# A change to a kernel

A Trainium2 kernel in raw Bass. Each change is traced through the code before it is run; then its result is given, and at the end why.

## The inputs

From the reference program:

~~~python
kernel_name = 'mk_macaron_d1_jaxref_r8_4761d8'
_drawn_inputs = setup_inputs
def setup_inputs(seed: int=0):
    np.random.seed(seed)
    _w = jnp.asarray
    def _L0_attn_setup():
        import jax, jax.numpy as jnp
        import numpy as np
        B, S, D = (2, 256, 256)
        H = 16
        HD = D // H
        key = jax.random.key(seed)
        ks = jax.random.split(key, 6)
        s = 1.0 / np.sqrt(D)
        return {'inputs': jax.random.normal(ks[0], (B, S, D), dtype=jnp.float32), 'w_q': jax.random.normal(ks[1], (D, D), dtype=jnp.float32) * s, 'w_k': jax.random.normal(ks[2], (D, D), dtype=jnp.float32) * s, 'w_v': jax.random.normal(ks[3], (D, D), dtype=jnp.float32) * s, 'w_o': jax.random.normal(ks[4], (D, D), dtype=jnp.float32) * s, 'b_o': jax.random.normal(ks[5], (D,), dtype=jnp.float32) * 0.02}
    _L0_attn_in = _L0_attn_setup()
    def _L0_ffn_setup():
        import jax, jax.numpy as jnp
        import numpy as np
        NUM_EXPERTS = 8
        TOP_K = 2
        key = jax.random.key(seed)
        ks = jax.random.split(key, 5)
        B, L, D, H = (2, 256, 256, 512)
        return {'layer_input': jax.random.normal(ks[0], (B, L, D), jnp.float32), 'router_weight': jax.random.normal(ks[1], (NUM_EXPERTS, D), jnp.float32) * 0.02, 'w_in': jax.random.normal(ks[2], (NUM_EXPERTS, 2 * H, D), jnp.float32) * 0.02, 'w_out': jax.random.normal(ks[3], (NUM_EXPERTS, D, H), jnp.float32) * 0.02, 'bias': jax.random.normal(ks[4], (D,), jnp.float32) * 0.02}
    _L0_ffn_in = _L0_ffn_setup()
    _d = {'L0_attn_inputs': _L0_attn_in['inputs'], 'L0_attn_w_q': _L0_attn_in['w_q'], 'L0_attn_w_k': _L0_attn_in['w_k'], 'L0_attn_w_v': _L0_attn_in['w_v'], 'L0_attn_w_o': _L0_attn_in['w_o'], 'L0_attn_b_o': _L0_attn_in['b_o'], 'L0_ffn_router_weight': _L0_ffn_in['router_weight'], 'L0_ffn_w_in': _L0_ffn_in['w_in'], 'L0_ffn_w_out': _L0_ffn_in['w_out'], 'L0_ffn_bias': _L0_ffn_in['bias']}
    _x0 = _d['L0_attn_inputs']
    _d['L0_attn_inputs'] = jax.random.normal(jax.random.fold_in(jax.random.key(seed), 1), (4, 256, 256), dtype=_x0.dtype)
    del _x0
    return _d
def setup_inputs(seed=0):
    import zlib
    import numpy as np
    out = dict(_drawn_inputs(seed))
    spreads = {}
    factors = {'L0_attn_b_o': 2.732,
     'L0_ffn_router_weight': 3.912,
     'L0_ffn_w_in': 3.387,
     'L0_ffn_w_out': 3.394}
    for name, (base, spread) in spreads.items():
        noise = np.random.default_rng([zlib.crc32(name.encode()), seed]).standard_normal(out[name].shape)
        drawn = base * np.exp(spread * noise) if base else spread * noise
        out[name] = jnp.asarray(drawn.astype(out[name].dtype))
    for name, factor in factors.items():
        out[name] = (out[name] * factor).astype(out[name].dtype)
    return out
~~~

## The kernel

This version passes the check below. Parts that the changes do not touch are left out, as marked.

~~~python
from contextlib import ExitStack
import numpy as np
import concourse.bass as bass
from concourse import mybir
ALU = mybir.AluOpType
ACT = mybir.ActivationFunctionType
F32 = mybir.dt.float32
F16 = mybir.dt.float16
BF16 = mybir.dt.bfloat16
I32 = mybir.dt.int32
U32 = mybir.dt.uint32
F32R = mybir.dt.float32r
AX_X = mybir.AxisListType.X
P = 128
BATCH, SEQ, D = 4, 256, 256
T = BATCH * SEQ
TILES = T // P
DK = D // P
E, TOPK, H = 8, 2, 512
HK = H // P
HEADS, HD = 16, 16
HPC = P // HD
HPAIRS = HEADS // 2
# ... lines 24 to 32 stand in the diff
SCATTERED = BLOCKS - LAST
S_EVEN, S_ODD = (SCATTERED + 1) // 2, SCATTERED // 2
ACC_BANK = (7, 5, 3, 2)
PE_ROWS = (((1, 1), (2, 1), (3, 1), (3, 0)), ((1, 1), (2, 1), (3, 1)))
DVE_ROWS = tuple(tuple((i, k) for i in range(T // P // 2) for k in range(TOPK) if (i, k) not in rows) for rows in PE_ROWS)
# ... lines 38 to 43 left out
AFTER = PEELED + 2 * LOOPED
EARLY = 3
CONSTS = 18
# ... lines 47 to 56 stand in the diff
WARM_LN = (5, 1, 0, 0)
TPAIRS = TILES // 2
EPS = 1e-5
def build(nc, x_in, wq_in, wk_in, wv_in, wo_in, bo_in, wr_in, win_in, wout_in, bias_in, out):
    with ExitStack() as ctx:
        def sb(name, shape, dt=F32):
            return ctx.enter_context(nc.sbuf_tensor(name, shape, dt))
        def sem(name):
            return ctx.enter_context(nc.semaphore(name))
        bank = [ctx.enter_context(nc.psum_tensor(f"bank{i}", [P, 512], F32)) for i in range(8)]
        gate_dram = nc.dram_tensor("gate_scratch", (TOPK * T, 1), F32, kind="Internal").ap()
        xn_dram = nc.dram_tensor("xn_scratch", (T, D), F32, kind="Internal").ap()
        y_dram = nc.dram_tensor("y_scratch", (TOPK * T + BLOCKS * P, D), F32, kind="Internal").ap()
# ... lines 70 to 72 left out
        w_lo = sb("w_lo", [P, E, DK, 2 * H], F32R)
        with ExitStack() as room:
            slot_hot = [room.enter_context(nc.sbuf_tensor(f"slot_hot{k}", [P, TILES, P], F32R)) for k in range(LAST)]
# ... lines 76 to 101 stand in the diff
            gT_lo = room_sb("gT_lo", [P, HK, P], F32R)
            wo_hi = [room_sb(f"wo_hi{u}", [P, HK, D], F32R) for u in range(2)]
            wo_lo = room_sb("wo_lo", [P, HK, D], F32R)
            gated_last = [room_sb(f"gated_last{part}", [P, D], F32R) for part in range(2)]
        with ExitStack() as room:
            gated_before = [room_sb("gated_before0", [P, D], F32R), room_sb("y_place", [P, D]),
                            room_sb("gated_before1", [P, D], F32R)]
        gated_rows = [gated_before[0::2], gated_last]
        arena = sb("arena", [P, 2 * 2 * D + 2 * H + 2 * HK * P + 3 * HK * D + 2 * D])
        def view(base, at, shape, dt=F32, names="abc"):
# ... lines 112 to 120 left out
        xn, at = view(arena, 0, [TILES, D])
        xn_late = view(arena, at, [TILES, D])[0]
        xnT, at = view(arena, at, [DK, T])
# ... lines 124 to 127 left out
        at = 0
# ... lines 129 to 131 left out
        sa, at = view(arena, at, [H])
        g, at = view(arena, at, [H])
# ... lines 134 to 140 left out
        ident_b = sb("ident_b", [P, P], BF16)
        neg_mask = sb("neg_mask", [P, P], BF16)
        before = sb("before", [P, P], F16)
# ... lines 144 to 189 left out
        neg_max = [sb(f"neg_max{u}", [P, 2, 2]) for u in range(2)]
        row_sum = placed[:, :, :, :].rearrange("p k i e -> p (k i e)")\
            .rearrange("p (b q h) -> p b q h", b=BATCH, q=2)
        inv_sum = sb("inv_sum", [P, 2, HEADS])
# ... lines 194 to 196 left out
        attn_w_loaded = sem("attn_w_loaded")
# ... lines 198 to 214 left out
        x_added = sem("x_added")
# ... lines 216 to 248 left out
        gated_lo_ready = sem("gated_lo_ready")
        spread_done = sem("spread_done")
        scattered = [sem(f"scattered{u}") for u in range(2)]
# ... lines 252 to 258 stand in the diff
        qk_ready = sem("qk_ready")
        tail_scored = sem("tail_scored")
        head_scored = sem("head_scored")
        tail_max_done = sem("tail_max_done")
        head_max_done = sem("head_max_done")
# ... lines 264 to 270 stand in the diff
        ctxT_done = sem("ctxT_done")
        ctxT_ready = sem("ctxT_ready")
        o_done = sem("o_done")
# ... lines 274 to 278 left out
        def y_bank(j):
            return 1 if isinstance(j, int) and j == BLOCKS - 1 else 6
# ... lines 281 to 286 stand in the diff
            return ap.unsqueeze(axis).to_broadcast(shape)
        x_rows = x_in.rearrange("b (j p) d -> p (b j) d", p=P)
# ... lines 289 to 293 left out
        def _(sp):
            for i in range(TPAIRS):
                rows = slice(2 * i, 2 * i + 2)
                sp.dma_start(x[:, rows, :], x_rows[:, rows, :]).then_inc(x_loaded[i], 16)
            sp.dma_start(wr[:, :, :], wr_in.rearrange("(k p) e -> p k e", p=P)).then_inc(router_loaded, 16)
            def load_w_out(e):
                sp.dma_start(w_out[:, e, :, :], wout_in[e].rearrange("(k p) n -> p k n", p=P)).then_inc(wout_loaded[e], 16)
            def pass_on_w_out():
# ... lines 302 to 307 stand in the diff
                load_w_in(e)
            load_w_out(0)
            load_w_out(1)
            load_w_in(EARLY)
            for parity in range(2):
                sp.wait_ge(gathered[parity], 16)
            load_w_out(2)
            for e in range(EARLY + 1, E):
                load_w_in(e)
                load_w_out(e - 1)
                sp.wait_ge(win_loaded[e - 1], 16)
            load_w_out(E - 1)
# ... lines 320 to 342 stand in the diff
                        if e == E // 2:
                            sp.wait_ge(gathered[0], 16 * (EVEN + 1))
                            sp.wait_ge(gathered[1], 16 * (ODD + 1))
                        load_w_out(e)
                    pass_on_w_out()
                sp.wait_ge(slots_ready, f + 1)
                sp.dma_start(gate_rows, gate[:, :, :].rearrange("p k i -> p (k i)")).then_inc(gates_stored, 16)
                sp.wait_ge(rows_zeroed, 16 * LAST * (f + 1))
                sp.wait_ge(scattered[0], 16 * S_EVEN * (f + 1))
                sp.wait_ge(scattered[1], 16 * S_ODD * (f + 1))
                for i in range(TPAIRS):
                    for k in range(TOPK):
                        sp.dma_start(y_in[:, 2 * i:2 * i + 2, k, :], y_rows[:, k, 2 * i:2 * i + 2, :])\
# ... lines 356 to 363 stand in the diff
            sp.wait_ge(out_stored, 16 * TPAIRS)
        @block.gpsimd
        def _(pool):
# ... lines 367 to 371 left out
            def iota(t, pattern, base, mult):
# ... lines 373 to 376 left out
            def inverse_root(phase, first=0, pairs=1):
                pool.wait_ge(var_ready, TPAIRS * phase + first + pairs)
                some = slice(2 * first, 2 * (first + pairs))
                pool.tensor_tensor(rstd[:, some], var_eps[:, some], minus_half[:, some], ALU.pow).then_inc(rstd_ready, pairs)
# ... lines 381 to 404 left out
            def add_bias(phase, b, first=0, pairs=TPAIRS):
                pool.wait_ge(xn_ready, TILES * phase + 2 * (first + pairs))
                rows = x[:, 2 * first:2 * (first + pairs), :]
                pool.tensor_tensor(rows, rows, bc(b[:, :], 1, [P, 2 * pairs, D]), ALU.add).then_inc(bias_added, pairs)
# ... lines 409 to 476 left out
        def _(act):
# ... lines 478 to 520 left out
            def copy_y(f, j, u, scatters_before):
# ... lines 522 to 526 left out
                act.activation(y[u][:, :], bank[6][:, 0:D], ACT.Copy).then_inc(y_copied, 1)
# ... lines 528 to 533 left out
            def ffn(f):
# ... lines 535 to 545 left out
                act.activation(e1[:, :], gap[:, :], ACT.Exp).then_inc(e1_ready, 1)
# ... lines 547 to 581 left out
            scale_rows(0)
            act.activation(e1[:, :], gap[:, :], ACT.Exp)
# ... lines 584 to 602 stand in the diff
                reach(act, probsT_done, 2 * (g - 2) + 2)
                for hh in range(2):
                    act.activation(probs[u][:, hh, 1:3, :],
                                   bank[u][:, hh * SEQ:(hh + 1) * SEQ].rearrange("p (k t) -> p k t", k=2), ACT.Exp,
                                   bias=neg_max[u][:, 1, hh:hh + 1],
                                   accum_out=row_sum[:, b, 1, head(p, hh):head(p, hh) + 1]).then_inc(tail_probs_ready, 1)
            def exp_head(g):
# ... lines 610 to 646 stand in the diff
                        copy_context((n - DIVIDE_LAG - 1) // HPAIRS)
                    if n >= QPAIRS + 1:
                        turn_out(2, (n - QPAIRS - 1,))
                turn_out(2, (TPAIRS - 2,))
                copy_context(BATCH - 1)
# ... lines 652 to 655 left out
        def _(dve):
# ... lines 657 to 663 left out
            def measure(phase, i):
# ... lines 665 to 671 left out
                dve.tensor_scalar(var_eps[:, two], mv[:, two, 1], EPS, None, ALU.add).then_inc(var_ready, 1)
            def scale(phase, i):
                to = xn_late if phase == 2 else xn
# ... lines 675 to 684 left out
            def split_low(e):
                for half in range(DK):
                    dve.wait_ge(w_hi_ready, DK * e + half + 1)
                    dve.tensor_tensor(w_lo[:, e, half, :], w_raw[:, e, half, :], w_hi[:, e, half, :].bitcast(F32),
                                      ALU.subtract).then_inc(w_lo_ready, 1)
            def route(f):
                for n, tiles in enumerate((range(TILES - 2), range(TILES - 2, TILES))):
# ... lines 692 to 700 left out
                    both = [P, TOPK, len(tiles), E]
# ... lines 702 to 705 left out
                dve.tensor_tensor(chosen[:, :, :], choice[:, 0, :, :], choice[:, 1, :, :], ALU.add).then_inc(chosen_ready, 1)
                dve.tensor_tensor(gap[:, :], best[:, :, 1], best[:, :, 0], ALU.subtract).then_inc(gap_ready, 1)
                both = [P, TOPK, TILES, E]
                pairs = "p k i e -> p (k i) e"
# ... lines 710 to 814 left out
            def settle(f, i):
# ... lines 816 to 820 left out
                dve.tensor_tensor(two, two, bank[ACC_BANK[i]][:, :], ALU.add).then_inc(x_added, 2)
            def settle_all(f):
                settle(f, 0)
                for i in range(TPAIRS):
                    if f == 0:
                        dve.wait_ge(x_added, 2 * i + 2)
# ... lines 827 to 833 left out
                    if f == 0:
# ... lines 835 to 841 left out
                        dve.tensor_scalar(var_eps[:, two], mv[:, two, 1], EPS, None, ALU.add).then_inc(var_ready, 1)
            def ffn(f):
# ... lines 844 to 850 left out
                first = expert(0)
# ... lines 852 to 879 left out
                settle_all(f)
            normalise(0)
# ... lines 882 to 893 stand in the diff
                reach(dve, tail_probs_ready, 2 * (g - 2) + 2)
                dve.tensor_reduce(neg_max[u][:, 1, :], bank[u][:, :].rearrange("p (h k) -> p h k", h=2),
                                  AX_X, ALU.max, negate=True).then_inc(tail_max_done, 1)
            def max_head(g):
# ... lines 898 to 919 stand in the diff
                rows = x[:, 2 * b:2 * b + 2, :]
                dve.tensor_tensor(rows, rows, bank[7][:, :].rearrange("p (q d) -> p q d", q=2), ALU.add)\
# ... lines 922 to 927 left out
            def sum_up(first, pairs):
                dve.wait_ge(stats_done, first + pairs)
                tiles = slice(2 * first, 2 * (first + pairs))
                for t in range(2 * first, 2 * (first + pairs)):
                    ins = dve.bn_aggr(mv[:, t, :], stats[:, t, :])
                then(ins)
# ... lines 934 to 953 stand in the diff
                        sum_up(0, BATCH - 1)
# ... lines 955 to 960 stand in the diff
            measure_batch(BATCH - 1)
            sum_up(TPAIRS - 1, 1)
            scale(2, TPAIRS - 1)
            ffn(1)
        @block.tensor
        def _(pe):
            def warm(n, into=5):
                for _ in range(n):
                    pe.matmul(bank[into][:, :], ones[:, :], bc(ones[:, :], 1, [P, 512 // P, P]), start=True, stop=True)
            def turn(phase, pairs=range(TPAIRS)):
                source = xn_late if phase == 2 else xn
                for pair in pairs:
# ... lines 973 to 975 left out
                    for k in range(DK):
                        for i in range(2):
                            at = k * 256 + i * P
                            last = pe.transpose(bank[pair % 2][:, at:at + P], source[:, 2 * pair + i, k * P:(k + 1) * P],
                                                ident[:, :])
                    last.then_inc(xnT_in_psum, 1)
            def score_experts(f, pairs):
                source = xnT_late if f else xnT
                for pair in pairs:
                    pe.wait_ge(xnT_ready, 8 * f + pair + 1)
                    for i in (2 * pair, 2 * pair + 1):
                        for k in range(DK):
                            last = pe.matmul(bank[LBANK[pair == TPAIRS - 1]][:, i * E:(i + 1) * E], source[:, k, i * P:(i + 1) * P], wr[:, k, :],
                                             start=(k == 0), stop=(k == DK - 1))
                    if pair >= TPAIRS - 2:
                        last.then_inc(logits_done, 1)
            def route(f):
# ... lines 993 to 1000 left out
                for i in range(TILES):
                    last = pe.matmul(bank[6][:, 0:E], ones[:, :], chosen[:, i, :], start=(i == 0), stop=(i == TILES - 1))
                last.then_inc(ranks_done, 1)
                warm(WARM_RANKS[f])
                pe.wait_ge(hot_ready, f + 1)
                for q in range(PAIRS):
                    last = pe.matmul(bank[7][:, 0:BLOCKS], row_hot[:, q, :], blk_pair[:, q, :], start=(q == 0),
                                     stop=(q == PAIRS - 1))
                last.then_inc(pairs_done, 1)
            def turn_block(f, j, u, gathers):
# ... lines 1011 to 1013 left out
                for k in range(DK):
                    last = pe.transpose(bank[5][:, k * P:(k + 1) * P], xb[u][:, k * P:(k + 1) * P], ident[:, :])
                last.then_inc(xT_in_psum, 1)
            def expert(j):
                return pe.value_load(block_expert[0:1, bass.ds(j, 1)], min_val=0, max_val=E - 1)
            def project(f, j, u, half, e):
# ... lines 1020 to 1025 left out
                for part, (tok, wts) in enumerate(((xT_hi, w_hi), (xT_lo, w_hi), (xT_hi, w_lo))):
# ... lines 1027 to 1032 left out
                    for k in range(DK):
                        last = pe.matmul(bank[2 * half + u][:, :], tok[u][:, k, :],
# ... lines 1035 to 1055 left out
            def spread(f, j):
# ... lines 1057 to 1060 left out
                for i in range(TPAIRS):
                    for t in (2 * i, 2 * i + 1):
                        for part, rows in enumerate(gated_rows[k]):
                            last = pe.matmul(acc(t), slot_hot[k][:, t, :], rows[:, :], start=(k == 0 and part == 0 and t % 2 == 0),
# ... lines 1065 to 1069 left out
            def add_scaled(f):
                for n, (i, k) in enumerate(PE_ROWS[f]):
                    pe.wait_ge(y_scaled, f * len(PE_ROWS[0]) + n + 1)
                    last_of = all(pair != i for pair, _ in PE_ROWS[f][n + 1:])
                    for t in (2 * i, 2 * i + 1):
                        last = pe.matmul(acc(t), ident[:, :], y_in[:, t, k, :], start=False, stop=(last_of and t % 2 == 1),
                                         skip_group_check=True)
                    if last_of:
                        last.then_inc(spread_done, 1)
            def ffn(f):
# ... lines 1080 to 1097 left out
                first = expert(0)
                project(f, 0, 0, 0, first)
                project(f, 0, 0, 1, first)
                second = expert(1)
# ... lines 1102 to 1126 left out
            pe.wait_ge(const_step, IDENT_CONSTS)
            warm(WARM_START)
            ffn(0)
# ... lines 1130 to 1136 stand in the diff
                pe.wait_ge(xnT_ready, TPAIRS + b + 1)
                if kk >= CHUNK_AHEAD and c:
# ... lines 1139 to 1144 stand in the diff
                                         start=(k == 0), stop=(k == DK - 1))
                last.then_inc(qk_done, 1)
# ... lines 1147 to 1201 stand in the diff
                if b < BATCH - 1:
                    pe.wait_ge(qk_ready, min(DK * (b + 2) + 1, CHUNKS))
                else:
                    pe.wait_ge(attn_added, b)
                for c in range(DK):
                    for qt in range(2):
                        heads = ctxv[:, qt, c * HPC:(c + 1) * HPC, :].rearrange("p h d -> p (h d)")
                        last = pe.transpose(bank[7][:, c * SEQ + qt * P:c * SEQ + (qt + 1) * P], heads, ident[:, :])
# ... lines 1210 to 1215 stand in the diff
                                         start=(c == 0), stop=(c == DK - 1))
# ... lines 1217 to 1240 stand in the diff
                        turn_context((n - DIVIDE_LAG - 1) // HPAIRS)
                    if n > DIVIDE_LAG + 1 and (n - DIVIDE_LAG - 2) % HPAIRS == 0:
                        project_out((n - DIVIDE_LAG - 2) // HPAIRS)
                    if n >= QPAIRS + 1:
                        turn(2, (n - QPAIRS - 1,))
                pe.wait_ge(attn_added, BATCH - 1)
# ... lines 1247 to 1281 left out
~~~

## The check

Each version is built for the chip and then run in the instruction-level simulator with its race detector on. The run must end, and the outputs must be finite and agree with the reference within bounds. A version can fail by a data race, a semaphore race, a deadlock, NaN or inf, wrong values, a read of memory that it has not written, or a refusal by the build. The simulator fills memory that was never written with NaN and refuses most reads of bytes that still belong to an earlier tile. The race detector takes semaphore waits and drains, with what follows from them, as order. Queue order serves between TensorE's matmuls and transposes, except in the row-tile case below; on another engine it does not order a compute instruction's write after an earlier compute instruction's read, whatever the distance. It also counts as data races, when nothing orders them, two engines on one PSUM bank and 32-partition quadrant, reads included; two matmuls from different row tiles of one tiling mode into one bank and quadrant; and two Pool instructions in which different Q7 cores both read or both write the same 16 partitions, the cores being counted from each operand's start partition. A wait on an engine's compute instruction covers its earlier compute instructions. Most reads of SBUF or PSUM bytes last written under another tensor's name are refused, padding included.

## Change 1, to the kernel above

~~~diff
--- before.py
+++ after.py
@@ -24,9 +24,9 @@
 CPAIRS = HPC // 2
 CHUNKS = BATCH * DK
 QPAIRS = BATCH * HPAIRS
-GROUP, STACK = P // 2, 3
+GROUP, STACK = P // 2, 4
 GROUP_HEADS = HPC // 2
-HEAD_KEYS = SEQ
+P_SCALE = 2.0 ** 15
 BLOCKS = (TOPK * T + E * (P - 1)) // P
 EVEN, ODD = (BLOCKS + 1) // 2, BLOCKS // 2
 LAST = 2
@@ -47,10 +47,11 @@
 IDENT_CONSTS = 3
 CHUNK_AHEAD = 5
 VBANK = (6, 4, 5, 3)
-HBANK = (2, 6)
+VTILES, VSLOTS = 6, 2
 LBANK = (3, 2)
 TURN_LAG, WEIGH_LAG = 2, 3
-DIVIDE_LAG = HPAIRS - 1 + WEIGH_LAG + 1
+LATE_VALUES = HPAIRS - 1 + WEIGH_LAG
+DIVIDE_LAG = LATE_VALUES + 1
 WARM_START, WARM_RANKS, WARM_PLAN, WARM_TURNED = 12, (11, 18), (6, 6), (4, 4)
 WARM_CONTEXT, WARM_SCORES, WARM_LAST = 4, 7, 3
 WARM_TURN = (5, 3)
@@ -76,26 +77,27 @@
         with ExitStack() as room:
             def room_sb(name, shape, dt=F32):
                 return room.enter_context(nc.sbuf_tensor(name, shape, dt))
-            v = room_sb("v", [P, TILES, HEADS, HD])
+            v = room_sb("v", [P, VTILES, HEADS, 3 * HD], BF16)
             stacks = [None] * DK
             with ExitStack() as inner_room:
                 stacks[0] = [inner_room.enter_context(nc.sbuf_tensor(f"{name}_stack0", [P, GROUP_HEADS, SEQ], F32R))
                              for name in ("q", "k")]
             xnT_late = room_sb("xnT_late", [P, DK, T])
             stacks[1] = [room_sb(f"{name}_stack1", [P, GROUP_HEADS, SEQ], F32R) for name in ("q", "k")]
-            wq, wk, wv, wo = [room_sb(name, [P, DK, D]) for name in ("wq", "wk", "wv", "wo")]
+            wq, wk, wv = [room_sb(name, [P, DK, D]) for name in ("wq", "wk", "wv")]
         w_out = sb("w_out", [P, E, HK, D])
         ctxT = wv
         xT_hi = [sb(f"xT_hi{u}", [P, DK, P], F32R) for u in range(2)]
         xT_lo = [sb(f"xT_lo{u}", [P, DK, P], F32R) for u in range(2)]
-        q_hi, q_lo = xT_hi, xT_lo
+        (q_hi, k_hi), (q_lo, k_lo) = xT_hi, xT_lo
         with ExitStack() as room:
-            pT = [room_sb(f"pT{u}", [P, 3, P]) for u in range(4)]
+            pT_hi = [room_sb(f"pT_hi{u}", [P, 3, P], F16) for u in range(4)]
+            pT_lo = [room_sb(f"pT_lo{u}", [P, 3, P], F16) for u in range(4)]
             ctxv = room_sb("ctxv", [P, 2, HEADS, HD])
             room_sb("xnT_place", [P, DK, T])
             probs = [room_sb(f"probs{u}", [P, 2, 3, P]) for u in range(2)]
-            k_hi = room_sb("k_hi", [P, DK, SEQ], F32R)
-            k_lo = room_sb("k_lo", [P, DK, SEQ], F32R)
+            wo = room_sb("wo", [P, DK, D])
+            v_rest = [room_sb(f"v_rest{u}", [P, HEADS, HD]) for u in range(VSLOTS)]
         with ExitStack() as room:
             room_sb("block_place", [P, 2 * 2 * D + 2 * H])
             gT_hi = room_sb("gT_hi", [P, HK, P], F32R)
@@ -252,7 +254,8 @@
         v_done = sem("v_done")
         v_ready = sem("v_ready")
         qk_done = sem("qk_done")
-        stacked = [[sem(f"stacked{c}{g}") for g in range(2)] for c in range(DK)]
+        stacked = [sem(f"stacked{c}") for c in range(DK)]
+        wo_loaded = sem("wo_loaded")
         qk_hi_ready = sem("qk_hi_ready")
         k_hi_ready = sem("k_hi_ready")
         k_lo_ready = sem("k_lo_ready")
@@ -264,7 +267,12 @@
         head_probs_ready = sem("head_probs_ready")
         tail_probs_ready = sem("tail_probs_ready")
         probsT_done = sem("probsT_done")
-        pT_ready = [sem(f"pT_ready{hh}") for hh in range(2)]
+        v_first_ready = sem("v_first_ready")
+        v_rest_ready = sem("v_rest_ready")
+        v_second_ready = sem("v_second_ready")
+        pT_hi_ready = [sem(f"pT_hi_ready{hh}") for hh in range(2)]
+        pT_lo_ready = sem("pT_lo_ready")
+        ctx_summed = sem("ctx_summed")
         pv_done = sem("pv_done")
         sums_inverted = sem("sums_inverted")
         ctx_ready = sem("ctx_ready")
@@ -281,6 +289,12 @@
         def reach(eng, signal, count):
             if not isinstance(count, int) or count > 0:
                 eng.wait_ge(signal, count)
+        def dve_high(g):
+            return g % 2 == 1
+        def value_place(t):
+            if t >= VTILES:
+                return bank[7][:, (t - VTILES) * D:(t - VTILES + 1) * D]
+            return bank[VBANK[t % 4]][:, 0:D]
         def head(p, hh):
             return p // CPAIRS * HPC + p % 2 * GROUP_HEADS + p % CPAIRS // 2 * 2 + hh
         def bc(ap, axis, shape):
@@ -302,6 +316,9 @@
                 for e in range(E):
                     sp.wait_ge(wout_loaded[e], 32)
                     sp.sem_inc(wout_ready)
+            def load_weights(pairs, loaded):
+                for dst, src in pairs:
+                    sp.dma_start(dst[:, :, :], src.rearrange("(k p) n -> p k n", p=P)).then_inc(loaded, 16)
             def load_w_in(e):
                 sp.dma_start(w_raw[:, e, :, :], win_in[e].rearrange("(k p) n -> p k n", p=P)).then_inc(win_loaded[e], 16)
             for e in range(EARLY):
@@ -320,23 +337,27 @@
             for dst, src in ((bias_half, bias_in), (bo, bo_in)):
                 sp.dma_start(dst[:, :], src.partition_broadcast(P)).then_inc(bias_loaded, 16)
             def stack(kk):
-                c = kk % DK
-                q_stack, k_stack = stacks[c]
+                to_q, to_k = [part[:, :, :].bitcast(F32) for part in stacks[kk % DK]]
                 sp.wait_ge(k_hi_ready, kk + 1)
+                if kk >= DK:
+                    sp.wait_ge(head_scored, CPAIRS * (kk - DK + 1))
+                for n in (0, 2):
+                    sp.dma_start(to_k[n:P:STACK, :, :], k_hi[:, :, :].bitcast(F32)).then_inc(stacked[kk % DK], 16)
+                sp.wait_ge(qk_hi_ready, kk + 1)
+                for n in (0, 1):
+                    sp.dma_start(to_q[n:P:STACK, :, :], q_hi[:, :, :].bitcast(F32)).then_inc(stacked[kk % DK], 16)
+                sp.wait_ge(k_lo_ready, kk + 1)
+                for n in (1, 3):
+                    sp.dma_start(to_k[n:P:STACK, :, :], k_lo[:, :, :].bitcast(F32)).then_inc(stacked[kk % DK], 16)
                 sp.wait_ge(qk_ready, kk + 1)
-                for g in range(2):
-                    if kk >= DK:
-                        sp.wait_ge(head_scored, (kk - DK) * CPAIRS + CPAIRS - 1 + g)
-                    rows = slice(GROUP * g, GROUP * (g + 1))
-                    for n in range(STACK):
-                        at = slice(GROUP * g + HD * n, GROUP * g + HD * (n + 1))
-                        for to, part in ((q_stack, (q_hi, q_hi, q_lo)[n][c]), (k_stack, (k_hi, k_lo, k_hi)[n][:, c, :])):
-                            if to is q_stack:
-                                part = part[:, :, :].rearrange("p q t -> p (q t)")
-                            sp.dma_start(to[at, :, :].bitcast(F32), part[rows, :].bitcast(F32)).then_inc(stacked[c][g], 16)
+                for n in (2, 3):
+                    sp.dma_start(to_q[n:P:STACK, :, :], q_lo[:, :, :].bitcast(F32)).then_inc(stacked[kk % DK], 16)
             for f in range(2):
                 if f:
-                    for kk in range(CHUNKS):
+                    stack(0)
+                    sp.wait_ge(x_added, TILES)
+                    load_weights(((wo, wo_in),), wo_loaded)
+                    for kk in range(1, CHUNKS):
                         stack(kk)
                     sp.wait_ge(logits_done, 4)
                     for e in range(E):
@@ -356,8 +377,7 @@
                             .then_inc(y_loaded[i], 16)
                 if f == 0:
                     sp.wait_ge(wo_lo_ready, BLOCKS)
-                    for dst, src in ((wq, wq_in), (wk, wk_in), (wv, wv_in), (wo, wo_in)):
-                        sp.dma_start(dst[:, :, :], src.rearrange("(k p) n -> p k n", p=P)).then_inc(attn_w_loaded, 16)
+                    load_weights(((wq, wq_in), (wk, wk_in), (wv, wv_in)), attn_w_loaded)
             for i in range(0, TILES, 2):
                 sp.wait_ge(x_added, TILES + i + 2)
                 sp.dma_start(out_rows[:, i:i + 2, :], x[:, i:i + 2, :]).then_inc(out_stored, 16)
@@ -584,19 +604,20 @@
             turn_out(1, (0,))
             act.wait_ge(x_added, TILES)
             def chunk(kk):
-                c = kk % DK
                 act.wait_ge(qk_done, kk + 1)
-                if kk >= DK:
-                    for g in range(2):
-                        act.wait_ge(stacked[c][g], 16 * 2 * STACK * (kk // DK))
-                act.activation(k_hi[:, c, :], bank[7][:, SEQ:2 * SEQ], ACT.Copy).then_inc(k_hi_ready, 1)
-                act.activation(q_hi[c][:, :, :], bank[7][:, 0:SEQ].rearrange("p (q t) -> p q t", q=2), ACT.Copy,
+                if kk:
+                    act.wait_ge(stacked[(kk - 1) % DK], 16 * 2 * STACK * ((kk - 1) // DK + 1))
+                act.activation(k_hi[:, :, :], bank[7][:, SEQ:2 * SEQ].rearrange("p (q t) -> p q t", q=2), ACT.Copy)\
+                    .then_inc(k_hi_ready, 1)
+                act.activation(q_hi[:, :, :], bank[7][:, 0:SEQ].rearrange("p (q t) -> p q t", q=2), ACT.Copy,
                                scale=1.0 / SEQ ** 0.5).then_inc(qk_hi_ready, 1)
-            def values(first, last):
-                for t in range(first, last):
-                    act.wait_ge(v_done, t + 1)
-                    act.activation(v[:, t, :, :], bank[VBANK[t % 4]][:, 0:D].rearrange("p (h d) -> p h d", h=HEADS), ACT.Copy)\
-                        .then_inc(v_ready, 1)
+            def value_first(t):
+                act.wait_ge(v_done, t + 1)
+                act.activation(v[:, t % VTILES, :, 0:HD], value_place(t).rearrange("p (h d) -> p h d", h=HEADS),
+                               ACT.Copy).then_inc(v_first_ready, 1)
+            def value_second(t):
+                act.wait_ge(v_rest_ready, t + 1)
+                act.activation(v[:, t % VTILES, :, HD:2 * HD], v_rest[t % VSLOTS][:, :, :], ACT.Copy).then_inc(v_second_ready, 1)
             def exp_tail(g):
                 b, p, u = g // HPAIRS, g % HPAIRS, g % 2
                 act.wait_ge(tail_max_done, g + 1)
@@ -610,37 +631,43 @@
                 b, p, u = g // HPAIRS, g % HPAIRS, g % 2
                 act.wait_ge(head_max_done, g + 1)
                 for hh in range(2):
-                    act.activation(probs[u][:, hh, 0, :], bank[HBANK[u]][:, hh * SEQ:hh * SEQ + P], ACT.Exp,
+                    act.activation(probs[u][:, hh, 0, :], bank[2][:, hh * P:(hh + 1) * P], ACT.Exp,
                                    bias=neg_max[u][:, 0, hh:hh + 1],
                                    accum_out=row_sum[:, b, 0, head(p, hh):head(p, hh) + 1]).then_inc(head_probs_ready, 1)
-            def copy_turned(g):
-                act.wait_ge(probsT_done, 2 * g + 2)
-                reach(act, pv_done, 2 * (g - 2) + 2)
-                act.activation(pT[g % 2 * 2 + 1][:, :, :], bank[4][:, 0:3 * P].rearrange("p (k t) -> p k t", k=3), ACT.Copy)\
-                    .then_inc(pT_ready[1], 1)
+            def high(g):
+                for hh in range(1 if dve_high(g) else 2):
+                    act.wait_ge(probsT_done, 2 * g + hh + 1)
+                    reach(act, pv_done, 2 * (g - 2) + hh + 1)
+                    act.activation(pT_hi[g % 2 * 2 + hh][:, :, :], bank[3 + hh][:, 0:3 * P].rearrange("p (k t) -> p k t", k=3),
+                                   ACT.Copy, scale=P_SCALE).then_inc(pT_hi_ready[hh], 1)
             def copy_context(b):
                 act.wait_ge(ctxT_done, b + 1)
-                act.activation(ctxT[:, :, :], bank[7][:, :].rearrange("p (k t) -> p k t", k=DK), ACT.Copy)\
+                act.activation(ctxT[:, :, :], bank[7][:, :].rearrange("p (k t) -> p k t", k=DK), ACT.Copy, scale=1.0 / P_SCALE)\
                     .then_inc(ctxT_ready, 1)
             def attend():
                 chunk(0)
-                values(0, 2)
+                value_first(0)
                 turn_out(1, (1,))
-                chunk(1)
+                value_first(1)
+                value_second(0)
                 turn_out(1, (2,))
-                values(2, 4)
+                value_second(1)
                 for n in range(QPAIRS + WEIGH_LAG):
                     if 1 <= n <= QPAIRS:
                         exp_head(n - 1)
                     if 0 <= n - TURN_LAG < QPAIRS:
-                        copy_turned(n - TURN_LAG)
+                        high(n - TURN_LAG)
                     if n < QPAIRS:
                         exp_tail(n)
                     if n == 0:
                         turn_out(1, (3,))
-                        values(4, 6)
-                    elif n == 1:
-                        values(6, 8)
+                        chunk(1)
+                    if n < 2 or n == LATE_VALUES:
+                        first = 6 if n == LATE_VALUES else 2 * n + 2
+                        for t in (first, first + 1):
+                            value_first(t)
+                        for t in (first, first + 1):
+                            value_second(t)
                     if (n + CHUNK_AHEAD) % CPAIRS == 0 and DK <= (n + CHUNK_AHEAD) // CPAIRS < CHUNKS:
                         chunk((n + CHUNK_AHEAD) // CPAIRS)
                     if n > DIVIDE_LAG and (n - DIVIDE_LAG - 1) % HPAIRS == 0:
@@ -882,12 +909,22 @@
             ffn(0)
             scale(1, TPAIRS - 1)
             def chunk(kk):
-                c = kk % DK
+                dve.wait_ge(k_hi_ready, kk + 1)
+                dve.tensor_tensor(k_lo[:, :, :], bank[7][:, SEQ:2 * SEQ].rearrange("p (q t) -> p q t", q=2),
+                                  k_hi[:, :, :].bitcast(F32), ALU.subtract).then_inc(k_lo_ready, 1)
                 dve.wait_ge(qk_hi_ready, kk + 1)
-                dve.tensor_tensor(k_lo[:, c, :], bank[7][:, SEQ:2 * SEQ], k_hi[:, c, :].bitcast(F32), ALU.subtract)
-                dve.scalar_tensor_tensor(q_lo[c][:, :, :], bank[7][:, 0:SEQ].rearrange("p (q t) -> p q t", q=2),
-                                         1.0 / SEQ ** 0.5, q_hi[c][:, :, :].bitcast(F32),
+                dve.scalar_tensor_tensor(q_lo[:, :, :], bank[7][:, 0:SEQ].rearrange("p (q t) -> p q t", q=2),
+                                         1.0 / SEQ ** 0.5, q_hi[:, :, :].bitcast(F32),
                                          ALU.mult, ALU.subtract).then_inc(qk_ready, 1)
+            def value_rest(t):
+                dve.wait_ge(v_first_ready, t + 1)
+                reach(dve, v_second_ready, t + 1 - VSLOTS)
+                dve.tensor_tensor(v_rest[t % VSLOTS][:, :, :], value_place(t).rearrange("p (h d) -> p h d", h=HEADS),
+                                  v[:, t % VTILES, :, 0:HD], ALU.subtract).then_inc(v_rest_ready, 1)
+            def value_third(t):
+                dve.wait_ge(v_second_ready, t + 1)
+                dve.tensor_tensor(v[:, t % VTILES, :, 2 * HD:3 * HD], v_rest[t % VSLOTS][:, :, :], v[:, t % VTILES, :, HD:2 * HD],
+                                  ALU.subtract).then_inc(v_ready, 1)
             def max_tail(g):
                 u = g % 2
                 dve.wait_ge(tail_scored, g + 1)
@@ -898,22 +935,32 @@
                 u = g % 2
                 dve.wait_ge(head_scored, g + 1)
                 reach(dve, head_probs_ready, 2 * (g - 2) + 2)
-                dve.tensor_reduce(neg_max[u][:, 0, :], bank[HBANK[u]][:, :].rearrange("p (h k) -> p h k", h=2)[:, :, 0:P],
+                dve.tensor_reduce(neg_max[u][:, 0, :], bank[2][:, 0:2 * P].rearrange("p (h k) -> p h k", h=2),
                                   AX_X, ALU.max, negate=True).then_inc(head_max_done, 1)
-            def copy_turned(g):
-                dve.wait_ge(probsT_done, 2 * g + 1)
-                reach(dve, pv_done, 2 * (g - 2) + 1)
-                dve.tensor_copy(pT[g % 2 * 2][:, :, :], bank[3][:, 0:3 * P].rearrange("p (k t) -> p k t", k=3))\
-                    .then_inc(pT_ready[0], 1)
-            def divide(b):
+            def low(g):
+                for hh in range(2):
+                    u = g % 2 * 2 + hh
+                    if hh and dve_high(g):
+                        dve.wait_ge(probsT_done, 2 * g + hh + 1)
+                        reach(dve, pv_done, 2 * (g - 2) + hh + 1)
+                        dve.tensor_scalar(pT_hi[u][:, :, :], bank[3 + hh][:, 0:3 * P].rearrange("p (k t) -> p k t", k=3),
+                                          P_SCALE, None, ALU.mult).then_inc(pT_hi_ready[hh], 1)
+                    dve.wait_ge(pT_hi_ready[hh], g + 1)
+                    dve.scalar_tensor_tensor(pT_lo[u][:, :, :], bank[3 + hh][:, 0:3 * P].rearrange("p (k t) -> p k t", k=3),
+                                             P_SCALE, pT_hi[u][:, :, :], ALU.mult, ALU.subtract).then_inc(pT_lo_ready, 1)
+            def add_up(b):
                 dve.wait_ge(pv_done, HEADS * (b + 1))
                 reach(dve, ctxT_done, b)
+                for qt in range(2):
+                    dve.tensor_reduce(ctxv[:, qt, :, :], bank[5 + qt][:, :].rearrange("p (h w d) -> p h d w", w=2, d=HD),
+                                      AX_X, ALU.add).then_inc(ctx_summed, 1)
+            def divide(b):
                 dve.reciprocal(inv_sum[:, :, :], row_sum[:, b, :, :]).then_inc(sums_inverted, 1)
                 dve.wait_ge(sums_inverted, b + 1)
-                dve.tensor_tensor(ctxv[:, :, :, :].rearrange("p q h d -> p (q h) d"),
-                                  bank[5][:, :].rearrange("p (h d) -> p h d", d=HD),
-                                  bc(inv_sum[:, :, :].rearrange("p q h -> p (q h)"), 2, [P, 2 * HEADS, HD]), ALU.mult)\
-                    .then_inc(ctx_ready, 1)
+                dve.wait_ge(ctx_summed, 2 * (b + 1))
+                heads = ctxv[:, :, :, :].rearrange("p q h d -> p (q h) d")
+                dve.tensor_tensor(heads, heads, bc(inv_sum[:, :, :].rearrange("p q h -> p (q h)"), 2, [P, 2 * HEADS, HD]),
+                                  ALU.mult).then_inc(ctx_ready, 1)
             def add_attention(b):
                 dve.wait_ge(bias_added, 2 * TPAIRS)
                 dve.wait_ge(o_done, b + 1)
@@ -934,20 +981,33 @@
                 dve.tensor_scalar(var_eps[:, tiles], mv[:, tiles, 1], EPS, None, ALU.add).then_inc(var_ready, pairs)
             def attend():
                 chunk(0)
-                chunk(1)
+                value_rest(0)
+                value_rest(1)
+                value_third(0)
+                value_third(1)
                 for n in range(QPAIRS + WEIGH_LAG):
                     if n >= DIVIDE_LAG and (n - DIVIDE_LAG) % HPAIRS == 0:
-                        divide((n - DIVIDE_LAG) // HPAIRS)
+                        add_up((n - DIVIDE_LAG) // HPAIRS)
                     if 1 <= n <= QPAIRS:
                         max_head(n - 1)
                     if n < QPAIRS:
                         max_tail(n)
+                    if n >= DIVIDE_LAG and (n - DIVIDE_LAG) % HPAIRS == 0:
+                        divide((n - DIVIDE_LAG) // HPAIRS)
                     if n > DIVIDE_LAG + 2 and (n - DIVIDE_LAG - 3) % HPAIRS == 0:
                         add_attention((n - DIVIDE_LAG - 3) // HPAIRS)
                     if 0 <= n - TURN_LAG < QPAIRS:
-                        copy_turned(n - TURN_LAG)
+                        low(n - TURN_LAG)
                     if n > DIVIDE_LAG + 3 and (n - DIVIDE_LAG - 4) % HPAIRS == 0:
                         measure_batch((n - DIVIDE_LAG - 4) // HPAIRS)
+                    if n == 0:
+                        chunk(1)
+                    if n < 2 or n == LATE_VALUES:
+                        first = 6 if n == LATE_VALUES else 2 * n + 2
+                        for t in (first, first + 1):
+                            value_rest(t)
+                        for t in (first, first + 1):
+                            value_third(t)
                     if (n + CHUNK_AHEAD) % CPAIRS == 0 and DK <= (n + CHUNK_AHEAD) // CPAIRS < CHUNKS:
                         chunk((n + CHUNK_AHEAD) // CPAIRS)
                     if n == QPAIRS:
@@ -955,6 +1015,7 @@
                     if n > QPAIRS:
                         scale(2, n - QPAIRS - 1)
                 scale(2, TPAIRS - 2)
+                add_up(BATCH - 1)
                 divide(BATCH - 1)
                 add_attention(BATCH - 1)
             attend()
@@ -1130,7 +1191,7 @@
             warm(WARM_TURN[0], 4)
             turn(1, (0,))
             warm(WARM_TURN[1], 4)
-            pe.wait_ge(attn_w_loaded, 64)
+            pe.wait_ge(attn_w_loaded, 48)
             pe.wait_ge(xnT_ready, TPAIRS + 1)
             def chunk(kk):
                 b, c = kk // DK, kk % DK
@@ -1139,6 +1200,8 @@
                     pe.wait_ge(attn_added, (kk - CHUNK_AHEAD) // DK + 1)
                 else:
                     reach(pe, qk_ready, kk)
+                    if kk == CPAIRS:
+                        pe.wait_ge(v_rest_ready, TILES)
                 for w, to in ((wq, 0), (wk, SEQ)):
                     for k in range(DK):
                         last = pe.matmul(bank[7][:, to:to + SEQ], w[:, k, c * P:(c + 1) * P], xnT[:, k, b * SEQ:(b + 1) * SEQ],
@@ -1147,55 +1210,62 @@
             def values(first, last):
                 for t in range(first, last):
                     pe.wait_ge(xnT_ready, TPAIRS + t // 2 + 1)
-                    reach(pe, v_ready, t - 3)
+                    if t < VTILES:
+                        reach(pe, v_rest_ready, t - 3)
+                    else:
+                        pe.wait_ge(qk_ready, CPAIRS)
                     for k in range(DK):
-                        last = pe.matmul(bank[VBANK[t % 4]][:, 0:D], xnT[:, k, t * P:(t + 1) * P], wv[:, k, :],
+                        last = pe.matmul(value_place(t), xnT[:, k, t * P:(t + 1) * P], wv[:, k, :],
                                          start=(k == 0), stop=(k == DK - 1))
                     last.then_inc(v_done, 1)
             def scores(tail, head):
                 jobs = []
                 if tail is not None:
-                    kk, g = tail // CPAIRS, tail % 2
-                    pe.wait_ge(stacked[kk % DK][g], 16 * 2 * STACK * (kk // DK + 1))
+                    kk = tail // CPAIRS
+                    pe.wait_ge(stacked[kk % DK], 16 * 2 * STACK * (kk // DK + 1))
                     if tail < 2:
                         pe.wait_ge(xnT_ready, TPAIRS + tail + 3)
                     reach(pe, tail_probs_ready, 2 * (tail - 2) + 2)
-                    jobs.append((tail, bank[tail % 2], 1, SEQ, tail_scored))
+                    jobs.append((tail, bank[tail % 2][:, :], 1, SEQ, tail_scored))
                 if head is not None:
-                    if head == 1:
-                        pe.wait_ge(v_ready, 5)
-                    reach(pe, head_probs_ready, 2 * (head - 2) + 2)
-                    jobs.append((head, bank[HBANK[head % 2]], 0, HEAD_KEYS, head_scored))
-                for g, to, tile, width, _ in jobs:
-                    q_stack, k_stack = stacks[g // CPAIRS % DK]
-                    rows = slice(g % 2 * GROUP, g % 2 * GROUP + STACK * HD)
-                    for hh in range(2):
+                    reach(pe, head_probs_ready, 2 * (head - 1) + 2)
+                    jobs.append((head, bank[2][:, 0:2 * P], 0, P, head_scored))
+                for hh in range(2):
+                    for g, to, tile, width, _ in jobs:
+                        q_stack, k_stack = stacks[g // CPAIRS % DK]
+                        rows = slice(g % 2 * GROUP, (g % 2 + 1) * GROUP)
                         s = g % CPAIRS // 2 * 2 + hh
-                        pe.matmul(to[:, hh * SEQ:hh * SEQ + width], q_stack[rows, s, tile * P:(tile + 1) * P],
+                        pe.matmul(to[:, hh * width:(hh + 1) * width], q_stack[rows, s, tile * P:(tile + 1) * P],
                                   k_stack[rows, s, 0:width], start=(hh == 0), stop=False, skip_group_check=True)
-                for g, to, tile, _, scored in jobs:
-                    pe.matmul(to[:, :].rearrange("p (h k) -> p h k", h=2)[:, :, tile * P:(tile + 1) * P], ident_b[:, :],
+                for g, to, tile, width, scored in jobs:
+                    pe.matmul(to.rearrange("p (h k) -> p h k", h=2)[:, :, width - P:width], ident_b[:, :],
                               bc(neg_mask[:, :], 1, [P, 2, P]), start=False, stop=True, skip_group_check=True)\
                         .then_inc(scored, 1)
             def turn_probs(g):
                 if g == 0:
-                    pe.wait_ge(v_ready, TILES)
+                    pe.wait_ge(v_rest_ready, VTILES)
                 for hh in range(2):
                     pe.wait_ge(head_probs_ready, 2 * g + hh + 1)
-                    reach(pe, pT_ready[hh], g)
+                    reach(pe, pT_lo_ready, 2 * (g - 1) + hh + 1)
                     for i in range(3):
                         last = pe.transpose(bank[3 + hh][:, i * P:(i + 1) * P], probs[g % 2][:, hh, i, :], ident[:, :])
                     last.then_inc(probsT_done, 1)
             def weigh(g):
                 b, p = g // HPAIRS, g % HPAIRS
                 if p == 0:
-                    reach(pe, ctx_ready, b)
+                    pe.wait_ge(v_ready, min(2 * b + 2, TILES))
+                    pe.wait_ge(v_rest_ready, VTILES)
+                    reach(pe, ctx_summed, 2 * b)
                 for hh in range(2):
-                    h = head(p, hh)
-                    pe.wait_ge(pT_ready[hh], g + 1)
+                    h, u = head(p, hh), g % 2 * 2 + hh
+                    pe.wait_ge(pT_lo_ready, 2 * g + hh + 1)
+                    both, second = slice(2 * HD * h, 2 * HD * (h + 1)), slice(2 * HD * h + HD, 2 * HD * (h + 1))
                     for i, (qt, kt) in enumerate(((0, 0), (1, 0), (1, 1))):
-                        last = pe.matmul(bank[5][:, qt * D + h * HD:qt * D + (h + 1) * HD], pT[g % 2 * 2 + hh][:, i, :],
-                                         v[:, 2 * b + kt, h, :], start=(kt == 0), stop=(kt == qt), skip_group_check=True)
+                        rows = v[:, (2 * b + kt) % VTILES, h, :]
+                        to = bank[5 + qt]
+                        pe.matmul(to[:, both], pT_hi[u][:, i, :], rows[:, 0:2 * HD], start=(kt == 0), stop=False)
+                        pe.matmul(to[:, second], pT_hi[u][:, i, :], rows[:, 2 * HD:3 * HD], start=False, stop=False)
+                        last = pe.matmul(to[:, both], pT_lo[u][:, i, :], rows[:, 0:2 * HD], start=False, stop=(kt == qt))
                     last.then_inc(pv_done, 1)
             def turn_context(b):
                 pe.wait_ge(ctx_ready, b + 1)
@@ -1210,6 +1280,7 @@
                 last.then_inc(ctxT_done, 1)
             def project_out(b):
                 pe.wait_ge(ctxT_ready, b + 1)
+                pe.wait_ge(wo_loaded, 16)
                 for qt in range(2):
                     for c in range(DK):
                         last = pe.matmul(bank[7][:, qt * D:(qt + 1) * D], ctxT[:, c, qt * P:(qt + 1) * P], wo[:, c, :],
@@ -1217,24 +1288,24 @@
                 last.then_inc(o_done, 1)
             def attend():
                 chunk(0)
-                values(0, 2)
+                values(0, 1)
                 turn(1, (1,))
-                chunk(1)
+                values(1, 2)
                 turn(1, (2,))
-                pe.wait_ge(x_added, TILES - 2)
-                values(2, 4)
                 pe.wait_ge(x_added, TILES)
                 for n in range(QPAIRS + WEIGH_LAG):
                     scores(n if n < QPAIRS else None, n - 1 if 1 <= n <= QPAIRS else None)
                     if n == 0:
                         turn(1, (3,))
-                        values(4, 6)
-                    elif n == 1:
-                        values(6, 8)
+                        chunk(1)
+                    if n < 2:
+                        values(2 * n + 2, 2 * n + 4)
                     if 0 <= n - TURN_LAG < QPAIRS:
                         turn_probs(n - TURN_LAG)
                     if n >= WEIGH_LAG:
                         weigh(n - WEIGH_LAG)
+                    if n == LATE_VALUES:
+                        values(VTILES, TILES)
                     if (n + CHUNK_AHEAD) % CPAIRS == 0 and DK <= (n + CHUNK_AHEAD) // CPAIRS < CHUNKS:
                         chunk((n + CHUNK_AHEAD) // CPAIRS)
                     if n > DIVIDE_LAG and (n - DIVIDE_LAG - 1) % HPAIRS == 0:
~~~

### Trace

1. Hunks in order.
- Constants: STACK 4, P_SCALE, VTILES 6, VSLOTS 2, LATE_VALUES = 10, DIVIDE_LAG = 11; HBANK removed.
- SBUF: `v` is bf16 [6,16,48]; `wo` moves rooms; `q_hi,k_hi`/`q_lo,k_lo` alias `xT_hi`/`xT_lo`; new `pT_hi`, `pT_lo` (f16), `v_rest`.
- Semaphores: one `stacked` per chunk, `wo_loaded`, `v_*_ready`, `pT_hi_ready`, `pT_lo_ready`, `ctx_summed`.
- `value_place`: tiles 6, 7 in bank 7.
- SP: `stack` writes `[n:P:4]`; `wo` loads late.
- ACT: `chunk`, `value_first/second`, `exp_head` on bank 2, `high`.
- DVE: `chunk`, `value_rest/third`, `low`, `add_up` on banks 5, 6.
- PE: `chunk`, `values`, `scores`, `turn_probs`, `weigh`, `project_out`, `attend`.

2. Constants: CPAIRS 4, CHUNKS 8, HPAIRS 8, QPAIRS 32. Chunks 2 to 7 issue at n = 3, 7, 11, 15, 19, 23. `attn_w_loaded` 48 is three DMAs.

3. Space. `v` grows from 8192 to 9216 bytes while `wo` (2048) leaves that room. The second room held 6144 (`pT`) + 4096 (`k_hi`, `k_lo`) and now holds 6144 + 2048 + 2048. Nothing grows. `wo` takes `k_hi`'s old offset, inside the bytes of `g`/`gT_hi`. Its load follows `stack(0)` and `x_added >= TILES`, both after ffn(0). `wo_loaded` guards its read.

4. Stack layout. Source [128, 256] goes to 32 partitions by 1024 elements, so partition n+4j slot s holds source row 4j+s. Group g, slot s then collects rows 64g+4j'+s with j' in 0..15. Is that one head? The old DMA mapped 64 rows onto 16 partitions by 4 slots in the same way, so the column order of `wq`, `wk` that makes it a head is unchanged. Pairs per n: hi·hi, q_hi·k_lo, q_lo·k_hi, lo·lo, contracted over 64 rows. The step is on dim 0 of a DMA operand; whether a DMA may step four partitions there, the Trainium skill does not say.

5. `stacked`. Eight DMAs give 128 = `16 * 2 * STACK`; only full multiples are awaited. Can chunk kk+2's DMAs fill chunk kk's count? `stack(kk+2)` waits `head_scored >= 4(kk+1)`, which follows PE's wait on that count. ACT `chunk(kk+1)` waits it before raising `k_hi_ready` kk+2, and `k_hi_ready` kk+3 comes later. That ACT wait also orders the rewrite of the single `k_hi`, `q_hi`; DVE's `k_lo`, `q_lo` writes follow `k_hi_ready`. DVE's reads of `k_hi` precede the lo DMAs through `k_lo_ready` and `qk_ready`.

6. Deadlock in chunks? PE `chunk(2)` at n=3 needs `qk_ready >= 2`, given at DVE n=0. `stack(2)` needs `head_scored >= 4`, issued at PE n=4, whose tail needs of `stacked` only `stacked[1] >= 128`. PE n=8 needs `stacked[0] >= 256`, supplied. `chunk(4)` at n=11 waits `v_rest_ready >= 8`, from DVE n=10. No cycle.

7. Banks 3 to 6 for values. Tile 0 bank 6, 1 bank 4, 2 bank 5, 3 bank 3, 4 bank 6, 5 bank 4. Tile 4 waits `v_rest_ready >= 1`, tile 5 `>= 2`; the DVE read follows ACT's through `v_first_ready`. `turn_probs(0)` and `weigh` wait `v_rest_ready >= 6` before reusing 3, 4, 5, 6. Each bank holds a single value tile at a time here.

8. Bank 7 at n = 10. PE `values(6, 8)`: tile 6 waits `qk_ready >= 4` (chunk 3's reads done), writes `bank[7][:, 0:256]`, then `last.then_inc(v_done, 1)` makes 7. Tile 7 waits only `xnT_ready` and the same `qk_ready >= 4`, both already met, and writes `bank[7][:, 256:512]` on all 128 partitions. ACT `value_first(6)` has `act.wait_ge(v_done, t + 1)`, that is 7, and reads `bank[7][:, 0:256]`.
Is that read ordered with tile 7's matmuls? `v_done >= 7` covers tile 6's matmuls and earlier ones only. Tile 7's matmuls wait on no `v_first_ready` or `v_rest_ready`. ACT's earlier waits at n=10 are `head_max_done >= 10`, `probsT_done` 17 and 18, `pv_done` up to 14 and `tail_max_done >= 11`; all stem from PE work issued before `values` at n=10. So a TensorE write and a ScalarE read share bank 7 and every quadrant with no order. The Trainium skill, "PSUM — Partial Sum Buffer", states that disjoint columns in one bank and quadrant still collide, and the check counts this as a race.

9. A second conflict in the same bank. DVE `value_rest(6)` waits `v_first_ready >= 7` and `v_second_ready >= 5`, then reads bank 7 columns 0:256. ACT `value_first(7)` waits `v_done >= 8` and reads columns 256:512 with no wait on `v_rest_ready`. Two engines read one bank unordered, which the check also counts.

10. Bank 7 in `chunk`. DVE's first instruction now waits only `dve.wait_ge(k_hi_ready, kk + 1)` and reads `bank[7][:, SEQ:2*SEQ]`. ACT's next instruction, the `q_hi` copy, reads `bank[7][:, 0:SEQ]` and raises `qk_hi_ready` afterwards. The old code waited `qk_hi_ready` before any DVE read of bank 7, and that wait moved below the first read. DVE's earlier waits belong to ffn(0) and `scale`, so nothing covers the `q_hi` copy, and the copy waits on nothing from DVE. At kk = 0 ScalarE and VectorE read bank 7 unordered. This is the earliest conflict, ahead of steps 8 and 9, and it repeats for all eight chunks.

11. Bank 2. `scores` waits `head_probs_ready >= 2*head`, so both exps of the previous head are done; those follow `head_max_done`. Tail and head jobs use different row tiles but banks 0/1 against bank 2. Successive heads alternate row tiles on bank 2 with that semaphore between them. Ordered.

12. Probabilities. For odd g, DVE reads bank 4 alone while ACT reads bank 3; `low` reads bank 3 after `pT_hi_ready[0]`. `turn_probs` waits `pT_lo_ready >= 2(g-1)+hh+1` before the bank is rewritten. exp is at most 1, times 32768 stays within f16. Whether an f16 stationary operand may meet bf16 `v`, the Trainium skill does not say.

13. `weigh` accumulation. Bank 5: `start=True` writes 32 columns, two accumulates follow. Bank 6: start at kt=0, five accumulates. A later head's start clears bits only after this group ends. Sums are hi·v1+lo·v1 and hi·v2+hi·v3+lo·v2, added by `add_up`; `copy_context` removes P_SCALE. `reach(pe, ctx_summed, 2*b)` guards reuse.

14. `v` slot reuse. Tiles 6, 7 overwrite slots 0, 1; `v_done >= 7` follows `weigh(7)` in PE order at n=10. `weigh(24)` waits `v_ready >= 8`. `v_rest` slot 0: `value_rest(2)` waits `v_second_ready >= 1` but overwrites what `value_third(0)` read on DVE, with `v_ready` never awaited by DVE; a further same-engine write after read, later than step 10.

15. Weighing. A build refusal over the strided DMA or mixed matmul types cannot be shown from the printed lines. The bank 7 conflict in `chunk(0)` has no ordering on any schedule and comes first; steps 14, 8 and 9 follow. The forecast is a data race.

Verdict before the run: it fails with a data race (chance of passing: 4 in 100).

### Result

The version failed with a data race.

~~~text
PsumBankConflict: PSUM bank conflict (core 0): DVE READ(bank7) and the earlier Activation READ(bank7) both use PSUM bank 7, partitions 0-31, and nothing orders them: the earlier instruction is Activation instruction #150 and engine DVE is only synchronized with Activation instructions through #149.
Prior Instruction I-1178 : ACT Activation out=[dt.float32r@xT_hi0_set:[[256, 128], [1, 256]]] in=[dt.float32@bank7_set:[[512, 128], [1, 256]], 0, 0.0625, 0] func=ActivationFunctionType.Copy  update:S[qk_hi_ready]++1
Current Instruction I-2588 : DVE TensorTensor wait:S[k_hi_ready]>=1 out=[dt.float32r@xT_lo1_set:[[256, 128], [1, 256]]] in=[dt.float32@bank7_set+256:[[512, 128], [1, 256]], dt.float32@xT_hi1_set:[[256, 128], [1, 256]]] op=AluOpType.subtract  update:S[k_lo_ready]++1
~~~

## Trying a fix

Step 10: I-1178 is the `q_hi` copy of `chunk(0)`, I-2588 the `k_lo` subtraction, waiting only on `k_hi_ready`. It needs `qk_hi_ready` first. The printed slips of steps 8, 9 and 14 are mended too: bank 7 handovers for tiles 6, 7, and `v_rest` reuse through `v_ready`.

~~~diff
--- before.py
+++ after.py
@@ -613,5 +613,5 @@
                                scale=1.0 / SEQ ** 0.5).then_inc(qk_hi_ready, 1)
             def value_first(t):
-                act.wait_ge(v_done, t + 1)
+                act.wait_ge(v_done, TILES if t >= VTILES else t + 1)
                 act.activation(v[:, t % VTILES, :, 0:HD], value_place(t).rearrange("p (h d) -> p h d", h=HEADS),
                                ACT.Copy).then_inc(v_first_ready, 1)
@@ -910,14 +910,13 @@
             scale(1, TPAIRS - 1)
             def chunk(kk):
-                dve.wait_ge(k_hi_ready, kk + 1)
+                dve.wait_ge(qk_hi_ready, kk + 1)
                 dve.tensor_tensor(k_lo[:, :, :], bank[7][:, SEQ:2 * SEQ].rearrange("p (q t) -> p q t", q=2),
                                   k_hi[:, :, :].bitcast(F32), ALU.subtract).then_inc(k_lo_ready, 1)
-                dve.wait_ge(qk_hi_ready, kk + 1)
                 dve.scalar_tensor_tensor(q_lo[:, :, :], bank[7][:, 0:SEQ].rearrange("p (q t) -> p q t", q=2),
                                          1.0 / SEQ ** 0.5, q_hi[:, :, :].bitcast(F32),
                                          ALU.mult, ALU.subtract).then_inc(qk_ready, 1)
             def value_rest(t):
-                dve.wait_ge(v_first_ready, t + 1)
-                reach(dve, v_second_ready, t + 1 - VSLOTS)
+                dve.wait_ge(v_first_ready, TILES if t >= VTILES else t + 1)
+                reach(dve, v_ready, t + 1 - VSLOTS)
                 dve.tensor_tensor(v_rest[t % VSLOTS][:, :, :], value_place(t).rearrange("p (h d) -> p h d", h=HEADS),
                                   v[:, t % VTILES, :, 0:HD], ALU.subtract).then_inc(v_rest_ready, 1)
~~~

Every ScalarE read of bank 7 now precedes VectorE's, and both value tiles are finished before either is read. `value_third(t - 2)` ends before its `v_rest` slot is rewritten, and its own wait covers ScalarE's read. The new waits need only work issued earlier, so no cycle arises. No space changes. The remaining risk lies in left-out lines, the accumulation groups in `weigh` without `skip_group_check`, and numerical bounds. Chance of passing: 77 in 100.

The patched version passed the check.

The run confirms the order on bank 7 in this simulator, not on a chip. It tested no hunk alone. The patch cures the fault; given up are the overlap of the `k_lo` subtraction with the `q_hi` copy, of tile 6's copy with tile 7's matmuls and of `value_rest(6)` with `value_first(7)`. "steps 8, 9 and 14": step 14 was no slip, so the `v_ready` wait is redundant. "Every ScalarE read" holds only within one chunk or value pair.

## Why change 1 failed

The check counts two engines on one bank and quadrant as a race when nothing orders them, reads included. The Trainium skill, "PSUM — Partial Sum Buffer", agrees: a ScalarE read overlapping a VectorE read, even on disjoint columns, raises `PSUM_COLLISION` and mostly returns wrong data. On a chip the data read could therefore be wrong whenever the two reads overlap.

In the original kernel both VectorE reads stood behind the wait on `qk_hi_ready`.

The trace in hindsight. Step 10 decided it, with the reported pair. The patched version also orders the conflicts of steps 8 and 9, whose failure was not run.

Step 3 is false in "inside the bytes of `g`/`gT_hi`". Unpadded, `wo` starts at 6144+2048+8192+6144 = 22528, inside `wo_lo` (20480 to 24576), if both rooms share a base.

Step 14's "further same-engine write after read", ranked in step 15, is no fault. `exp_tail(0)` waits `tail_max_done >= 1`, which covers `value_third(0)`. It precedes `value_first(2)`, which `value_rest(2)` awaits. For tile 4, `exp_tail(1)` and `tail_max_done >= 2` do the same.

Step 1 is false in "one `stacked` per chunk": the list has `DK` = 2 semaphores, and the eight chunks share them through `kk % DK`, as step 5 takes them.

The build accepts the strided DMA and the f16/bf16 matmul; on a chip these were not run.

To carry over. When a wait is split or moved so that one engine starts reading a PSUM bank earlier, check that every access of the other engine to that bank and quadrant is ordered before or after the moved read, not just the copy whose data is consumed. Disjoint columns and read against read give no protection.
